# Rescheduling of the block boundary: next block's key projection and layernorm moved into the previous block's tail, four normalised-input buffers, separate residual load, thinner spread of the score tiles

A Trainium2 kernel in raw Bass, reviewed for correctness before it was run.

## The reference

~~~python
import numpy as np
import jax
import jax.numpy as jnp
def _softmax(x, axis=-1):
    return jax.nn.softmax(x, axis=axis)
def _gelu(x):
    return jax.nn.gelu(x, approximate=True)
def _silu(x):
    return jax.nn.silu(x)
def _sigmoid(x):
    return jax.nn.sigmoid(x)
def _layernorm(x, axis=-1, eps=1e-05):
    m = jnp.mean(x, axis=axis, keepdims=True)
    v = jnp.var(x, axis=axis, keepdims=True)
    return (x - m) / jnp.sqrt(v + eps)
def _scatter_add(tgt, idx, src, axis=0):
    return tgt.at[idx].add(src)
def _segment_sum(src, seg, n):
    return jax.ops.segment_sum(src, seg, n)
kernel_name = 'mk_xattn_ffn_d1_seqx_r4_6466b8'
def setup_inputs(seed: int=0):
    np.random.seed(seed)
    _w = jnp.asarray
    def _rec_inputs():
        import jax
        import jax.numpy as jnp
        _rk = jax.random.key(seed)
        x = 7.22e-05 + 1 * jax.random.normal(jax.random.fold_in(_rk, 1), (16, 128, 512), jnp.float32)
        _lenS = 128 - jax.random.randint(jax.random.fold_in(_rk, 7), (16,), 0, max(1, 128 // 4) + 1, jnp.int32)
        _lenS2 = 128 - jax.random.randint(jax.random.fold_in(_rk, 8), (16,), 0, max(1, 128 // 4) + 1, jnp.int32)
        _ctx_2048P = jax.random.normal(jax.random.fold_in(_rk, 11), (16, 16, 512), jnp.float32)
        _ctx_2048c = jax.random.dirichlet(jax.random.fold_in(_rk, 511), 0.3 * jnp.ones((16,), jnp.float32), (16, 128))
        _ctx_2048t = jnp.einsum('bsk,bkd->bsd', _ctx_2048c, _ctx_2048P)
        _ctx_2048t = _ctx_2048t * jax.lax.rsqrt(jnp.mean(jnp.square(_ctx_2048t)) + 1e-12) * 0.953939
        ctx_2048 = 4.13588e-05 + 0.999923 * (_ctx_2048t + 0.3 * jax.random.normal(jax.random.fold_in(_rk, 611), (16, 128, 512), jnp.float32))
        return (x, ctx_2048)
    x, ctx_2048 = _rec_inputs()
    def _L0_xattn_setup():
        import jax, jax.numpy as jnp
        import numpy as np
        import math
        EMBED = 512
        HEADS = 32
        GROUPS = 8
        GROUP_HEADS = HEADS // GROUPS
        HEAD_DIM = EMBED // HEADS
        B, S = (4, 256)
        key = jax.random.key(seed)
        ks = jax.random.split(key, 8)
        sc = 0.02
        return {'q': jax.random.normal(ks[0], (B, S, EMBED), jnp.float32), 'k': jax.random.normal(ks[1], (B, S, EMBED), jnp.float32), 'v': jax.random.normal(ks[2], (B, S, EMBED), jnp.float32), 'Wq': jax.random.normal(ks[3], (EMBED, EMBED), jnp.float32) * sc, 'Wk': jax.random.normal(ks[4], (GROUPS * HEAD_DIM, EMBED), jnp.float32) * sc, 'Wv': jax.random.normal(ks[5], (GROUPS * HEAD_DIM, EMBED), jnp.float32) * sc, 'Wfc': jax.random.normal(ks[6], (EMBED, EMBED), jnp.float32) * sc, 'bfc': jnp.zeros((EMBED,), jnp.float32)}
    _L0_xattn_all = _L0_xattn_setup()
    _L0_xattn_in = {k: v for k, v in _L0_xattn_all.items() if k in ('Wq', 'Wk', 'Wv', 'Wfc', 'bfc')}
    del _L0_xattn_all
    def _L0_ffn_setup():
        import jax, jax.numpy as jnp
        import numpy as np
        BF16 = jnp.bfloat16
        E4M3 = jnp.float8_e4m3fn
        FEATURES = 512
        HIDDEN = 2048
        B, S = (4, 512)
        def _qdot(x, w, out_dtype=BF16):
            return jnp.dot(x.astype(E4M3), w.astype(E4M3), preferred_element_type=out_dtype)
        key = jax.random.key(seed)
        k1, k2, k3 = jax.random.split(key, 3)
        x = jax.random.normal(k1, (B, S, FEATURES), dtype=BF16)
        w_gating = jax.random.normal(k2, (2, FEATURES, HIDDEN), dtype=jnp.float32) / np.sqrt(FEATURES)
        w_linear = jax.random.normal(k3, (HIDDEN, FEATURES), dtype=jnp.float32) / np.sqrt(HIDDEN)
        return {'x': x, 'w_gating': w_gating, 'w_linear': w_linear}
    _L0_ffn_all = _L0_ffn_setup()
    _L0_ffn_in = {k: v for k, v in _L0_ffn_all.items() if k in ('w_gating', 'w_linear')}
    del _L0_ffn_all
    return {'x': x, 'ctx_2048': ctx_2048, 'L0_xattn_Wq': _L0_xattn_in['Wq'], 'L0_xattn_Wk': _L0_xattn_in['Wk'], 'L0_xattn_Wv': _L0_xattn_in['Wv'], 'L0_xattn_Wfc': _L0_xattn_in['Wfc'], 'L0_xattn_bfc': _L0_xattn_in['bfc'], 'L0_ffn_w_gating': _L0_ffn_in['w_gating'], 'L0_ffn_w_linear': _L0_ffn_in['w_linear']}
def reference(x, ctx_2048, L0_xattn_Wq, L0_xattn_Wk, L0_xattn_Wv, L0_xattn_Wfc, L0_xattn_bfc, L0_ffn_w_gating, L0_ffn_w_linear):
    import jax
    import jax.numpy as jnp
    def _L0_xattn_ref(q, k, v, Wq, Wk, Wv, Wfc, bfc):
        import jax, jax.numpy as jnp
        import numpy as np
        import math
        EMBED = 512
        HEADS = 32
        GROUPS = 8
        GROUP_HEADS = HEADS // GROUPS
        HEAD_DIM = EMBED // HEADS
        B, S = (4, 256)
        N, S_, _ = q.shape
        qh = (q @ Wq.T).reshape(N, S_, HEADS, HEAD_DIM).transpose(0, 2, 1, 3)
        kh = (k @ Wk.T).reshape(N, S_, GROUPS, HEAD_DIM).transpose(0, 2, 1, 3)
        vh = (v @ Wv.T).reshape(N, S_, GROUPS, HEAD_DIM).transpose(0, 2, 1, 3)
        kh = jnp.repeat(kh, GROUP_HEADS, axis=1)
        vh = jnp.repeat(vh, GROUP_HEADS, axis=1)
        score = jnp.einsum('bhqd,bhkd->bhqk', qh, kh) / math.sqrt(HEAD_DIM)
        attn = jax.nn.softmax(score, axis=-1)
        out = jnp.einsum('bhqk,bhkd->bhqd', attn, vh)
        out = out.transpose(0, 2, 1, 3).reshape(N, S_, EMBED)
        return out @ Wfc.T + bfc
    def _L0_ffn_ref(x, w_gating, w_linear):
        import jax, jax.numpy as jnp
        import numpy as np
        BF16 = jnp.bfloat16
        E4M3 = jnp.float8_e4m3fn
        FEATURES = 512
        HIDDEN = 2048
        B, S = (4, 512)
        def _qdot(x, w, out_dtype=BF16):
            return jnp.dot(x.astype(E4M3), w.astype(E4M3), preferred_element_type=out_dtype)
        ff_gate = _qdot(x, w_gating[0])
        gate_value = jax.nn.gelu(ff_gate)
        ff1 = _qdot(x, w_gating[1])
        activations = gate_value * ff1
        outputs = _qdot(activations, w_linear)
        return outputs
    x = x + _L0_xattn_ref(_layernorm(x, axis=-1), ctx_2048, ctx_2048, L0_xattn_Wq, L0_xattn_Wk, L0_xattn_Wv, L0_xattn_Wfc, L0_xattn_bfc)
    x = x + _L0_ffn_ref(_layernorm(x, axis=-1), L0_ffn_w_gating, L0_ffn_w_linear)
    return x
_drawn_inputs = setup_inputs
def setup_inputs(seed=0):
    import zlib
    import numpy as np
    out = dict(_drawn_inputs(seed))
    spreads = {'L0_xattn_bfc': (0.0, 0.1)}
    factors = {'L0_xattn_Wq': 2.781, 'L0_xattn_Wk': 2.773}
    for name, (base, spread) in spreads.items():
        noise = np.random.default_rng([zlib.crc32(name.encode()), seed]).standard_normal(out[name].shape)
        drawn = base * np.exp(spread * noise) if base else spread * noise
        out[name] = jnp.asarray(drawn.astype(out[name].dtype))
    for name, factor in factors.items():
        out[name] = (out[name] * factor).astype(out[name].dtype)
    return out
~~~

## The kernel before

This version passed the check below.

Parts that the change does not touch are left out, as marked.

~~~python
from contextlib import ExitStack
import concourse.bass as bass
from concourse import mybir
F32 = mybir.dt.float32
F32R = mybir.dt.float32r
F16 = mybir.dt.float16
BF16 = mybir.dt.bfloat16
FP8 = mybir.dt.float8e4
ALU = mybir.AluOpType
ACT = mybir.ActivationFunctionType
AX_X = mybir.AxisListType.X
P = 128
D = 512
KT = D // P
BATCHES = 16
SEQ = 128
NB = 4
TOK = NB * SEQ
BLOCKS = BATCHES // NB
HEADS, GROUPS, HD = 32, 8, 16
HPG = HEADS // GROUPS
PAIRS = GROUPS // 2
HIDDEN = 2048
HT = HIDDEN // P
EPS = 1e-5
FP8_MAX = 240.0
NEG, ONE, QUARTER = -1.0, 1.0, HD ** -0.5
TILES = NB * GROUPS
LAG = 3
PBUF = LAG + 1
VPARTS = 3
VW = VPARTS * HD + 1
UHEADS = 2 * HPG
USES = HEADS // UHEADS
CHUNK = 1024
MAX_ROWS = 4
SROWS = 96
W_KV, W_Q, W_FC, W_GATE, W_LIN = 0, 1, 3, 5, 5 + HT
CHUNKS = W_LIN + HT // 2
W_EARLY = 8
LIN_PIECES = [(0, 0), (0, 2), (2, 4), (4, 6), (6, 8), (8, 11), (11, 14), (14, 16)]
SLOTS = TILES + LAG + 1
K_MOVES = PAIRS * 2 * 3
Q_MOVES = PAIRS * 3
SCORES_BESIDE = {3: [(0, 0), (0, 1)], 4: [(0, 2), (0, 3)], 5: [(0, 4), (0, 5)], 6: [(0, 6), (0, 7)],
                 8: [(1, 0)], 9: [(1, 1)], 10: [(1, 2)], 11: [(1, 3)], 12: [(1, 4)], 13: [(1, 5)],
                 14: [(1, 6)], 15: [(1, 7)]}
MAX_BESIDE = 8
def xattn_ffn_kernel(nc, x_d, ctx_d, w_d, bfc_d, out_d):
    ctx = ExitStack()
    with ctx:
        def sb(name, shape, dt):
            return ctx.enter_context(nc.sbuf_tensor(name, shape, dt))
        def shared(first, second):
            with ExitStack() as inner:
                a = [inner.enter_context(nc.sbuf_tensor(*s)) for s in first]
            b = [ctx.enter_context(nc.sbuf_tensor(*s)) for s in second]
            return a + b
        def sem(name):
            return ctx.enter_context(nc.semaphore(name))
# ... lines 61 to 74 left out
        cin = sb("cin", [P, KT, TOK], F32)
        cq = sb("cq", [P, 2, KT, TOK], F32R)
        xT, p32, phi, plo = shared(
            [("xT", [P, 2, KT, TOK], F32R)],
            [("p32", [P, PBUF, TOK], F32), ("phi", [P, PBUF, TOK], F16), ("plo", [P, PBUF, TOK], F16)])
        khl = sb("khl", [P, 2, TOK], F32R)
        xn, qs = shared([("xn", [P, 2, D], F32)], [("qs", [P, PAIRS, HPG, TOK], F32R)])
        ks = sb("ks", [P, PAIRS, 2, TOK], F32R)
        vt = sb("vt", [P, NB, GROUPS, VW], BF16)
        vhalf, vsum, vrest, gate, ff, prod = shared(
            [("vhalf", [P, NB, P], F32), ("vsum", [P, NB, P], F32), ("vrest", [P, NB, P], F32)],
            [("gate", [P, 2, TOK], BF16), ("ff", [P, 2, TOK], BF16), ("prod", [P, 2, TOK], BF16)])
        mx = sb("mx", [P, 2, PAIRS, HPG], F32)
# ... lines 88 to 100 left out
        mv2 = sb("mv2", [P, 2], F32)
        var2 = sb("var2", [P, 1], F32)
        rstd2 = sb("rstd2", [P, 1], F32)
        bank = [ctx.enter_context(nc.psum_tensor(f"bank{i}", [P, D], F32)) for i in range(8)]
        A, T, O, G = bank[0:2], bank[2:4], bank[4:6], bank[6:8]
        x_in = [sem(f"x_in{b}") for b in range(NB)]
        c_in = sem("c_in")
        w_in = [sem(f"w_in{i}") for i in range(2)]
        b_in = sem("b_in")
        k_stacked = sem("k_stacked")
        q_stacked = sem("q_stacked")
        m_stacked = [sem(f"m_stacked{i}") for i in range(2)]
        stored = [sem(f"stored{b}") for b in range(NB)]
# ... lines 114 to 140 left out
        def tok(b):
            return slice(b * SEQ, (b + 1) * SEQ)
        def is_first(t):
            return isinstance(t, int) and t == 0
        block = ctx.enter_context(nc.Block())
        @block.sync
        def _(sp):
            def load_chunk(c):
                if c >= 2:
                    sp.wait_ge(w_used, c - 1)
                sp.dma_start(stage[:, c % 2, :], w_d[c]).then_inc(w_in[c % 2], 16)
            def stack_k(t):
                sp.wait_ge(k_lo, t + 1)
                if is_first(t):
                    sp.wait_ge(zeroed, 1)
                for pair in range(PAIRS):
                    for par in range(2):
                        for slot, part in enumerate((0, 0, 1)):
                            src, dst = 32 * pair + HD * par, 32 * slot + HD * par
                            sp.dma_start(ks[dst:dst + HD, pair, par, :].bitcast(F32),
                                         khl[src:src + HD, part, :].bitcast(F32)).then_inc(k_stacked, 16)
            def stack_q(t, js):
                sp.wait_ge(q_lo, HPG * t + js.stop)
                for pair in range(PAIRS):
                    for slot, part in enumerate((0, 1, 0)):
                        sp.dma_start(qs[32 * slot:32 * slot + 32, pair, js, :].bitcast(F32),
                                     cq[32 * pair:32 * pair + 32, part, js, :].bitcast(F32)).then_inc(q_stacked, 16)
            def stack_max(t, i):
                sp.wait_ge(mrow_ok, NB * t + i + 1)
                n = PAIRS * HPG
                for r in range(MAX_ROWS):
                    sp.dma_start(qs[SROWS + r:SROWS + r + 1, :, :, tok(i)].rearrange("o a j k -> o (a j) k").bitcast(F32),
                                 mrow[r * n:(r + 1) * n, i % 2, :].bitcast(F32)).then_inc(m_stacked[i % 2], 16)
            def store(f, i):
                sp.wait_ge(out_ok, NB * f + i + 1)
                sp.dma_start(out_d[f, i], x1[:, i, :]).then_inc(stored[i], 16)
            def next_input(t, i):
                sp.wait_ge(xb_ok, NB * t + i + 1)
                sp.dma_start(xin[:, i, :], x_d[t + 1, i]).then_inc(x_in[i], 16)
            def moves(t, last):
                first = is_first(t)
                if not last:
                    sp.wait_ge(c_lo, KT * (t + 1))
                    sp.dma_start(cin[:, :, :], ctx_d[t + 1]).then_inc(c_in, 16)
                stack_k(t)
                if first:
                    stack_q(t, slice(0, HPG // 2))
                    stack_q(t, slice(HPG // 2, HPG))
                    for c in range(W_FC + 2, W_EARLY):
                        load_chunk(c)
                else:
                    stack_q(t, slice(0, HPG))
                stack_max(t, 0)
                if not first:
                    stack_max(t, 1)
                for n in range(SLOTS):
                    i, g = divmod(n, GROUPS)
                    if first and W_EARLY + n < CHUNKS:
                        load_chunk(W_EARLY + n)
                    if first and n == 2:
                        stack_max(t, 1)
                    if g == 2 and 1 <= i < NB - 1:
                        stack_max(t, i + 1)
                    if g == 2 and i and not first:
                        store(t - 1, i - 1)
                    if g == 6 and i and not last:
                        next_input(t, i - 1)
                if not last:
                    next_input(t, NB - 1)
            for b in range(2):
                sp.dma_start(xin[:, b, :], x_d[0, b]).then_inc(x_in[b], 16)
            load_chunk(W_KV)
            sp.dma_start(cin[:, :, :], ctx_d[0]).then_inc(c_in, 16)
            for b in range(2, NB):
                sp.dma_start(xin[:, b, :], x_d[0, b]).then_inc(x_in[b], 16)
            load_chunk(W_Q)
            sp.dma_start(bias[:, :], bfc_d.partition_broadcast(P)).then_inc(b_in, 16)
            for c in (W_Q + 1, W_FC, W_FC + 1):
                load_chunk(c)
# ... lines 220 to 225 left out
            for i in range(NB):
                sp.wait_ge(stored[i], 16 * BLOCKS)
        @block.tensor
        def _(pe):
            def three(out, a, b, first, last):
                pe.matmul(out, a[1], b[0], start=first, stop=False)
                pe.matmul(out, a[0], b[1], start=False, stop=False)
                return pe.matmul(out, a[0], b[0], start=False, stop=last)
            def project_k(t):
                if is_first(t):
                    pe.wait_ge(w_used, W_KV + 1)
                else:
                    pe.wait_ge(phi_ok, TILES * t)
                for k in range(KT):
                    pe.wait_ge(c_lo, KT * t + k + 1)
                    mm = three(T[0][:, :], [wk[:, p, k, :] for p in range(2)], [cq[:, p, k, :] for p in range(2)],
                               k == 0, k == KT - 1)
                mm.then_inc(k_done, 1)
            def project_v(t):
                if not is_first(t):
                    pe.wait_ge(orec_ok, NB * USES * t)
                for b in range(NB):
# ... lines 248 to 252 left out
                    if b % 2:
                        mm.then_inc(v_done, 1)
            def turn_x(t, b):
                pe.wait_ge(xn_ok, NB * t + b + 1)
                if b == 0 and not is_first(t):
                    pe.wait_ge(mrow_ok, NB * t)
                if b >= 2:
                    pe.wait_ge(xT_lo, NB * t + b - 1)
                if is_first(t) and b == 0:
                    pe.wait_ge(consts, 1)
                for k in range(KT):
                    mm = pe.transpose(A[b % 2][:, k * P:(k + 1) * P], xn[:, b % 2, k * P:(k + 1) * P], ident[:, :])
                mm.then_inc(xT_done, 1)
            def project_q(t, j):
                if j == 0:
                    pe.wait_ge(xT_lo, NB * t + NB)
                    if is_first(t):
                        pe.wait_ge(w_used, W_Q + 2)
                if j >= 2:
                    pe.wait_ge(q_lo, HPG * t + j - 1)
                for k in range(KT):
                    mm = three(A[j % 2][:, :], [wq[:, p, k, j * P:(j + 1) * P] for p in range(2)],
                               [xT[:, p, k, :] for p in range(2)], k == 0, k == KT - 1)
                mm.then_inc(q_done, 1)
            def scores(t, i, s):
                pair, j0 = s // 2, 2 * (s % 2)
                n = GROUPS * i + s
# ... lines 280 to 282 left out
                if n >= 2:
                    pe.wait_ge(max_ok, TILES * t + n - 1)
                if i and s == 1:
                    pe.wait_ge(mrow_ok, NB * t + i)
                for j in range(2):
                    mm = pe.matmul(A[(s + 1) % 2][:, 2 * SEQ * j:2 * SEQ * (j + 1)], qs[0:SROWS, pair, j0 + j, tok(i)],
                                   ks[0:SROWS, pair, :, tok(i)], start=True, stop=True)
                mm.then_inc(s_done, 1)
            def turn_max(t, i):
                pe.wait_ge(mneg_ok, NB * t + i + 1)
                pe.transpose(A[0][:, 0:P], mneg[:, :].bitcast(F32), ident[:, :]).then_inc(mT_done, 1)
            def scores_t(t, n):
                i, g = divmod(n, GROUPS)
# ... lines 296 to 299 left out
                if n >= 2:
                    pe.wait_ge(phi_ok, TILES * t + n - 1)
                pe.matmul(T[n % 2][:, :], ks[0:SROWS + MAX_ROWS, g // 2, g % 2, tok(i)],
                          qs[0:SROWS + MAX_ROWS, g // 2, :, tok(i)], start=True, stop=True).then_inc(st_done, 1)
            def weigh_values(t, n):
                i, g = divmod(n, GROUPS)
                m = n // 2
                pe.wait_ge(plo_ok, TILES * t + n + 1)
                if n == 0:
                    pe.wait_ge(v_ok, t + 1)
# ... lines 310 to 326 left out
            def project_out(t, i):
# ... lines 328 to 330 left out
                for k in range(KT):
                    mm = three(G[1][:, :], [aoT[:, p, k, :] for p in range(2)], [wfc[:, p, k, :] for p in range(2)],
                               k == 0, k == KT - 1)
                mm.then_inc(fc_done, 1)
            def turn_x2(t, i):
                pe.wait_ge(xn2_ok, NB * t + i + 1)
                for k in range(KT):
                    mm = pe.transpose(G[1][:, k * P:(k + 1) * P], xn2[:, k * P:(k + 1) * P], ident[:, :])
                mm.then_inc(x2T_done, 1)
            turn = pe.alloc_register("turn")
            def in_register(value):
# ... lines 342 to 345 left out
            def up(f, u):
                count = in_register(HT * f + u if u else NB * (f + 1))
                pe.wait_ge(w_used, W_LIN)
                pe.wait_ge(gate_ok if u else x2T_ok, count)
                for k in range(KT):
                    mm = pe.matmul(G[0][:, :], wgate8[:, u, k, 0, :], x2T[:, k, :], start=k == 0, stop=k == KT - 1)
                mm.then_inc(gate_done, 1)
                if u:
                    pe.wait_ge(w_used, W_LIN)
                    pe.wait_ge(ff_ok, count)
                for k in range(KT):
                    mm = pe.matmul(G[1][:, :], wgate8[:, u, k, 1, :], x2T[:, k, :], start=k == 0, stop=k == KT - 1)
                mm.then_inc(ff_done, 1)
            def down(f, i, lo, hi):
                if lo == hi:
                    return
                if lo == 0:
                    count = in_register(NB * f + i if i else HT * (f + 1))
                    pe.wait_ge(w_used, CHUNKS)
                    pe.wait_ge(y_ok if i else act_ok, count)
                for h in range(lo, hi):
                    mm = pe.matmul(G[0][:, :], act8[:, h, tok(i)], wlin8[:, h, :], start=h == 0, stop=h == HT - 1)
                if hi == HT:
                    mm.then_inc(lin_done, 1)
            def step(t, last):
                first = is_first(t)
                if first:
                    turn_x(t, 0)
                    turn_x(t, 1)
                project_k(t)
                if not first:
                    turn_out(t - 1, NB - 1)
                project_v(t)
                turn_x(t, 2)
                if not first:
                    project_out(t - 1, NB - 1)
                turn_x(t, 3)
                project_q(t, 0)
                if not first:
                    turn_x2(t - 1, NB - 1)
                for j in range(1, HPG):
                    project_q(t, j)
                for u in range(HT):
                    if not first:
                        up(t - 1, u)
                    if u == MAX_BESIDE:
                        turn_max(t, 0)
                    for i, s in SCORES_BESIDE.get(u, []):
                        scores(t, i, s)
                for n in range(SLOTS):
                    i, g = divmod(n, GROUPS)
                    if g == 0 and i + 1 < NB:
                        turn_max(t, i + 1)
                    if i + 2 < NB:
                        scores(t, i + 2, g)
                    if n < TILES:
                        scores_t(t, n)
                    if not first and n < TILES:
                        down(t - 1, i, *LIN_PIECES[g])
                    if 0 <= n - LAG < TILES:
                        weigh_values(t, n - LAG)
                    if g == 4 and 1 <= i < NB:
                        turn_out(t, i - 1)
                    if g == 6 and 1 <= i < NB:
                        project_out(t, i - 1)
                    if g == 1 and i >= 2:
                        turn_x2(t, i - 2)
                    if n == TILES + 2 and not last:
                        turn_x(t + 1, 0)
                if not last:
                    turn_x(t + 1, 1)
            step(0, False)
            with pe.Fori(1, BLOCKS - 1) as t:
                step(t, False)
            step(BLOCKS - 1, True)
            f = BLOCKS - 1
            turn_out(f, NB - 1)
# ... lines 423 to 429 left out
        def _(act):
            def weight_hi(c, pairs):
# ... lines 432 to 434 left out
                ins.then_inc(w_hi, 1)
            def context_hi(t, k):
                if k == 0:
                    act.wait_ge(c_in, 16 * (t + 1))
# ... lines 439 to 446 left out
            def values_hi(t):
                act.wait_ge(v_sum, 2 * t + 2)
                act.copy(vt[:, :, :, 0:HD], vsum[:, :, :].rearrange("p b (g d) -> p b g d", g=GROUPS)).then_inc(v_hi, 1)
            def values_mid(t):
                act.wait_ge(v_rest, t + 1)
                act.copy(vt[:, :, :, HD:2 * HD],
                         vrest[:, :, :].rearrange("p b (g d) -> p b g d", g=GROUPS)).then_inc(v_mid, 1)
            def xT_high(t, b):
                act.wait_ge(xT_done, NB * t + b + 1)
                if b == 0 and not is_first(t):
                    act.wait_ge(pv_done, TILES * t)
                act.copy(xT[:, 0, :, tok(b)], A[b % 2][:, :].rearrange("p (k n) -> p k n", k=KT)).then_inc(xT_hi, 1)
            def keys_hi(t):
# ... lines 460 to 469 left out
            def weights(t, n):
# ... lines 471 to 474 left out
                if n >= PBUF:
                    act.wait_ge(pv_done, TILES * t + n - PBUF + 1)
                act.activation(phi[:, n % PBUF, :], T[n % 2][:, :], ACT.Exp, scale=QUARTER).then_inc(phi_ok, 1)
            def out_hi(t, i):
# ... lines 479 to 485 left out
            def up_out(f, u):
# ... lines 487 to 489 left out
                if u == 0:
                    act.wait_ge(v_ok, f + 2 if not (isinstance(f, int) and f == BLOCKS - 1) else BLOCKS)
                act.copy(gate[:, u % 2, :], G[0][:, :]).then_inc(gate_ok, 1)
                act.wait_ge(ff_done, HT * f + u + 1)
# ... lines 494 to 509 left out
                weight_hi(c, [(w[:, 0, 2 * h:2 * h + 2, :], stage[:, c % 2, :].rearrange("p (k n) -> p k n", k=2))])
            def step(t, last):
                first = is_first(t)
                if first:
                    for k in range(KT):
                        context_hi(t, k)
                xT_high(t, 0)
                xT_high(t, 1)
                if first:
                    square_hi(W_Q, wq, 0)
                    square_hi(W_Q + 1, wq, 1)
                keys_hi(t)
                if not first:
                    out_hi(t - 1, NB - 1)
                values_half(t)
                xT_high(t, 2)
                xT_high(t, 3)
                values_hi(t)
                values_mid(t)
                if first:
                    select_rows()
                queries_hi(t, 0)
# ... lines 532 to 539 left out
                    if not first:
                        up_out(t - 1, u)
                    if u == MAX_BESIDE:
                        max_rows(t, 0)
                for n in range(SLOTS):
                    i, g = divmod(n, GROUPS)
                    if g == 0 and i + 1 < NB:
                        max_rows(t, i + 1)
                    if g == 0 and i and not first:
                        down_out(t - 1, i - 1)
                    if n < TILES:
                        weights(t, n)
                    if g == 4 and 1 <= i < NB:
                        out_hi(t, i - 1)
                    if g == 1 and i >= 2:
                        x2_out(t, i - 2)
                    if TILES - KT <= n < TILES and not last:
                        context_hi(t + 1, n - TILES + KT)
            half = KT * P
            weight_hi(W_KV, [(wk[:, 0, :, :], stage[:, 0, 0:half].rearrange("p (k n) -> p k n", k=KT)),
                             (wv[:, :, 0, :], stage[:, 0, half:2 * half].rearrange("p (k n) -> p k n", k=KT))])
            step(0, False)
            with act.Fori(1, BLOCKS - 1) as t:
                step(t, False)
# ... lines 564 to 572 left out
        def _(dve):
# ... lines 574 to 592 left out
            def chunk(c):
                if c < W_GATE:
                    square_lo(c, wfc, c - W_FC)
                else:
                    weight_fp8(c)
            def context_lo(t, k):
                dve.wait_ge(c_hi, KT * t + k + 1)
                low(cq[:, 1, k, :], cin[:, k, :], cq[:, 0, k, :]).then_inc(c_lo, 1)
            turn = dve.alloc_register("turn")
            def norm_stats(t, b):
                count = NB * t + b + 1
                dve.wait_ge(x_in[b], 16 * (t + 1))
                dve.bn_stats(bn1[:, b, :], xin[:, b, :]).then_inc(stat1, 1)
                if not isinstance(count, int):
                    dve.reg_mov(turn, count)
                    count = turn
                dve.wait_ge(consts, 1)
                dve.wait_ge(stat1, count)
                dve.bn_aggr(mv1[:, b, :], bn1[:, b, :]).then_inc(mv1_ok, 1)
                dve.wait_ge(mv1_ok, count)
                dve.tensor_scalar(var1[:, b:b + 1], mv1[:, b, 1:2], EPS, None, ALU.add).then_inc(var1_ok, 1)
            def norm_apply(t, b):
                dve.wait_ge(rstd1_ok, NB * t + b + 1)
                if b >= 2:
                    dve.wait_ge(xT_done, NB * t + b - 1)
                elif b == 0 and not is_first(t):
                    dve.wait_ge(st_done, TILES * t)
                dve.tensor_scalar(xn[:, b % 2, :], xin[:, b, :], mv1[:, b, 0:1], rstd1[:, b:b + 1],
                                  ALU.subtract, ALU.mult).then_inc(xn_ok, 1)
            def keys_lo(t):
                dve.wait_ge(k_hi, t + 1)
                low(khl[:, 1, :], T[0][:, :], khl[:, 0, :]).then_inc(k_lo, 1)
            def values_sum(t):
                for h in range(2):
                    dve.wait_ge(v_half, 2 * t + h + 1)
                    dve.tensor_tensor(vsum[:, 2 * h:2 * h + 2, :],
                                      O[h][:, :].rearrange("p (b a n) -> p b a n", b=2, a=2)[:, :, 0, :],
                                      vhalf[:, 2 * h:2 * h + 2, :], ALU.add).then_inc(v_sum, 1)
            def xT_low(t, b):
                dve.wait_ge(xT_hi, NB * t + b + 1)
                low(xT[:, 1, :, tok(b)], A[b % 2][:, :].rearrange("p (k n) -> p k n", k=KT),
                    xT[:, 0, :, tok(b)]).then_inc(xT_lo, 1)
            def queries_lo(t, j):
                dve.wait_ge(q_hi, HPG * t + j + 1)
                low(cq[:, 1, j, :], A[j % 2][:, :], cq[:, 0, j, :]).then_inc(q_lo, 1)
            def maxima(t, i, s):
                pair, j0 = s // 2, 2 * (s % 2)
                dve.wait_ge(s_done, TILES * t + GROUPS * i + s + 1)
                dve.tensor_reduce(mx[:, :, pair, j0:j0 + 2].rearrange("p a j -> p j a"),
                                  A[(s + 1) % 2][:, :].rearrange("p (j a k) -> p j a k", j=2, a=2),
                                  AX_X, ALU.max).then_inc(max_ok, 1)
            def negated(t, i):
                flat = mx[:, :, :, :].rearrange("p a r j -> p (a r j)")
                dve.wait_ge(max_ok, TILES * t + GROUPS * (i + 1))
                dve.tensor_scalar(mneg[:, 0:HEADS], flat, NEG, None, ALU.mult).then_inc(mhi_ok, 1)
                dve.wait_ge(mhi_ok, NB * t + i + 1)
                dve.scalar_tensor_tensor(mneg[:, HEADS:2 * HEADS], flat, NEG, mneg[:, 0:HEADS].bitcast(F32),
                                         ALU.mult, ALU.subtract).then_inc(mneg_ok, 1)
            def sums(t, m):
                b = m % 2
                o = O[b][:, 0:UHEADS * VW].rearrange("p (h c) -> p h c", h=UHEADS)
                dve.wait_ge(pv_done, TILES * t + 2 * m + 2)
                dve.tensor_reduce(osum[:, b, :].rearrange("p (h d) -> p h d", h=UHEADS),
                                  o[:, :, 0:VPARTS * HD].rearrange("p h (a d) -> p h d a", a=VPARTS),
                                  AX_X, ALU.add).then_inc(osum_ok, 1)
                dve.reciprocal(orec[:, b, :].rearrange("p (h o) -> p h o", o=1), o[:, :, VW - 1:VW]).then_inc(orec_ok, 1)
            def divide(t, m):
# ... lines 660 to 671 left out
            def residual(t, i):
                dve.wait_ge(fc_done, NB * t + i + 1)
                dve.wait_ge(xb_ok, NB * t + i + 1)
                dve.tensor_tensor(x1[:, i, :], x1[:, i, :], G[1][:, :], ALU.add).then_inc(x1_ok, 1)
                dve.wait_ge(x1_ok, NB * t + i + 1)
                dve.bn_stats(bn2[:, :], x1[:, i, :]).then_inc(stat2, 1)
                dve.wait_ge(consts, 1)
                dve.wait_ge(stat2, NB * t + i + 1)
                dve.bn_aggr(mv2[:, :], bn2[:, :]).then_inc(mv2_ok, 1)
                dve.wait_ge(mv2_ok, NB * t + i + 1)
                dve.tensor_scalar(var2[:, :], mv2[:, 1:2], EPS, None, ALU.add).then_inc(var2_ok, 1)
            def norm2_apply(t, i):
                dve.wait_ge(rstd2_ok, NB * t + i + 1)
                dve.tensor_scalar(xn2[:, :], x1[:, i, :], mv2[:, 0:1], rstd2[:, 0:1],
                                  ALU.subtract, ALU.mult).then_inc(xn2_ok, 1)
            def product(f, u):
                dve.wait_ge(gelu_ok, HT * f + u + 1)
# ... lines 689 to 696 left out
            def finish(f, i):
                dve.wait_ge(y_ok, NB * f + i + 1)
                dve.tensor_tensor(x1[:, i, :], x1[:, i, :], y[:, :], ALU.add).then_inc(out_ok, 1)
            def step(t, last):
                first = is_first(t)
                if first:
                    for b in range(2):
                        norm_stats(t, b)
                    for b in range(2):
                        norm_apply(t, b)
                    keys_values_lo()
                    for k in range(KT):
                        context_lo(t, k)
                xT_low(t, 0)
                xT_low(t, 1)
                if first:
                    square_lo(W_Q, wq, 0)
                    square_lo(W_Q + 1, wq, 1)
                keys_lo(t)
                if not first:
                    out_lo(t - 1, NB - 1)
                norm_stats(t, 2)
                norm_apply(t, 2)
                values_sum(t)
                xT_low(t, 2)
                if not first:
                    residual(t - 1, NB - 1)
                norm_stats(t, 3)
                norm_apply(t, 3)
                if not first:
                    norm2_apply(t - 1, NB - 1)
                xT_low(t, 3)
                for j in range(HPG):
                    queries_lo(t, j)
                if first:
                    for c in range(W_FC, W_EARLY):
                        chunk(c)
                for u in range(HT):
                    if not first:
# ... lines 736 to 744 left out
                for n in range(SLOTS):
                    i, g = divmod(n, GROUPS)
                    m, odd = divmod(n - LAG - 2, 2)
                    dividing = not odd and 0 <= m < NB * USES
                    if dividing:
                        sums(t, m)
                    if i + 2 < NB:
                        maxima(t, i + 2, g)
                    if dividing:
                        divide(t, m)
                    if g == GROUPS - 1 and i + 2 < NB:
                        negated(t, i + 2)
                    if first and W_EARLY + n < CHUNKS:
                        chunk(W_EARLY + n)
                    if g == 1 and i and not first:
                        finish(t - 1, i - 1)
                    if g == 5 and 1 <= i < NB:
                        out_lo(t, i - 1)
                    if g == 7 and 1 <= i < NB:
                        residual(t, i - 1)
                    if g == 0 and i >= 2:
                        norm2_apply(t, i - 2)
                    if not last:
                        if n in (22, 30):
                            norm_stats(t + 1, (n - 22) // 8)
                        if TILES - KT <= n < TILES:
                            context_lo(t + 1, n - TILES + KT)
                        if n in (TILES, TILES + 2):
                            norm_apply(t + 1, (n - TILES) // 2)
            half = KT * P
            kv = [stage[:, 0, h * half:(h + 1) * half].rearrange("p (k n) -> p k n", k=KT) for h in range(2)]
            def keys_values_lo():
                weight_lo(W_KV, [(wk[:, 1, :, :], kv[0], wk[:, 0, :, :]), (wv[:, :, 1, :], kv[1], wv[:, :, 0, :])])
            step(0, False)
            with dve.Fori(1, BLOCKS - 1) as t:
# ... lines 780 to 793 left out
        def _(pool):
            def rstd(dst, var, n):
                return pool.tensor_tensor(dst, var, half_neg[:, 0:n], ALU.pow)
            def norm_rstd(t, b):
                pool.wait_ge(var1_ok, NB * t + b + 1)
                rstd(rstd1[:, b:b + 1], var1[:, b:b + 1], 1).then_inc(rstd1_ok, 1)
            def norm2_rstd(t, i):
                pool.wait_ge(var2_ok, NB * t + i + 1)
                rstd(rstd2[:, :], var2[:, :], 1).then_inc(rstd2_ok, 1)
            def values_parts(t):
                def part(n):
                    return vt[:, :, :, n * HD:(n + 1) * HD]
                rest = vrest[:, :, :].rearrange("p b (g d) -> p b g d", g=GROUPS)
                pool.wait_ge(v_hi, t + 1)
                pool.tensor_tensor(rest, vsum[:, :, :].rearrange("p b (g d) -> p b g d", g=GROUPS), part(0),
                                   ALU.subtract).then_inc(v_rest, 1)
                pool.wait_ge(v_mid, t + 1)
                pool.tensor_tensor(part(2), rest, part(1), ALU.subtract).then_inc(v_ok, 1)
            def weights_lo(t, n):
                pool.wait_ge(phi_ok, TILES * t + n + 1)
                pool.tensor_tensor(plo[:, n % PBUF, :], p32[:, n % PBUF, :], phi[:, n % PBUF, :],
                                   ALU.subtract).then_inc(plo_ok, 1)
            def add_bias(t, i):
                if is_first(t):
                    pool.wait_ge(x_in[i], 16)
                else:
                    pool.wait_ge(stored[i], 16 * t)
                pool.tensor_tensor(x1[:, i, :], xin[:, i, :], bias[:, :], ALU.add).then_inc(xb_ok, 1)
            def step(t, last):
                first = is_first(t)
                if first:
                    norm_rstd(t, 0)
                    norm_rstd(t, 1)
                norm_rstd(t, 2)
                if not first:
                    norm2_rstd(t - 1, NB - 1)
                norm_rstd(t, 3)
                values_parts(t)
                for n in range(SLOTS):
                    i, g = divmod(n, GROUPS)
                    if n < TILES:
                        weights_lo(t, n)
                    if g == 5 and 1 <= i < NB:
                        add_bias(t, i - 1)
                    if g == 7 and 1 <= i < NB:
                        norm2_rstd(t, i - 1)
                    if n in (22, 30) and not last:
                        norm_rstd(t + 1, (n - 22) // 8)
                add_bias(t, NB - 1)
            pool.memset(ident[:, :], 0.0).then_inc(filled, 1)
            pool.memset(max_sel[:, :, :], 0.0).then_inc(filled, 1)
            pool.memset(mneg[:, :].bitcast(F32), 0.0)
            pool.memset(vt[:, :, :, VW - 1:VW], 1.0)
            pool.memset(half_neg[:, :], -0.5)
            pool.wait_ge(filled, 2)
            pool.affine_select(out=ident[:, :], in_=ident[:, :], compare_op=ALU.not_equal, fill=1.0, base=0,
                               pattern=[[-1, P]], channel_multiplier=1).then_inc(filled, 1)
            pool.wait_ge(filled, 3)
            rows = max_sel[SROWS:P, :, :]
            pool.affine_select(out=rows, in_=rows, compare_op=ALU.not_equal, fill=1.0, base=0,
                               pattern=[[-1, 2], [0, P]], channel_multiplier=1).then_inc(filled, 1)
            pool.wait_ge(filled, 4)
            pool.affine_select(out=rows, in_=rows, compare_op=ALU.not_equal, fill=1.0, base=-2,
                               pattern=[[-1, 2], [0, P]], channel_multiplier=1).then_inc(consts, 1)
            pool.wait_ge(consts, 1)
            pool.memset(ks[:, :, :, :].bitcast(F32), 0.0).then_inc(zeroed, 1)
            pool.wait_ge(b_in, 16)
            step(0, False)
            with pool.Fori(1, BLOCKS - 1) as t:
# ... lines 863 to 865 left out
def kernel(**inputs):
# ... lines 867 to 889 left out
    args = [nc.dram_tensor(k, v.shape, mybir.dt.from_np(v.dtype), kind="ExternalInput").ap() for k, v in arrays.items()]
    out = nc.dram_tensor("out", (BLOCKS, NB, SEQ, D), F32, kind="ExternalOutput").ap()
# ... lines 892 to 895 left out
~~~

## The change

The change fills idle engine time where one block of four batches hands over to the next. Context splitting, layernorm, the key projection and the first x transpose of block t+1 now run in the late slots of block t, with one `xn` buffer per batch. The residual is loaded from DRAM straight into `x1`, so `xin` is free for prefetch as soon as the normalised copy exists. Score tiles and row-maximum transposes are spread by slot tables instead of a fixed two-batch lead.

~~~diff
--- before.py
+++ after.py
@@ -41,12 +41,18 @@
 LIN_PIECES = [(0, 0), (0, 2), (2, 4), (4, 6), (6, 8), (8, 11), (11, 14), (14, 16)]
 SLOTS = TILES + LAG + 1
 K_MOVES = PAIRS * 2 * 3
 Q_MOVES = PAIRS * 3
-SCORES_BESIDE = {3: [(0, 0), (0, 1)], 4: [(0, 2), (0, 3)], 5: [(0, 4), (0, 5)], 6: [(0, 6), (0, 7)],
-                 8: [(1, 0)], 9: [(1, 1)], 10: [(1, 2)], 11: [(1, 3)], 12: [(1, 4)], 13: [(1, 5)],
-                 14: [(1, 6)], 15: [(1, 7)]}
-MAX_BESIDE = 8
+SCORES_BESIDE = {5: [(0, 0), (0, 1)], 6: [(0, 2), (0, 3)], 7: [(0, 4), (0, 5)], 8: [(0, 6), (0, 7)],
+                 10: [(1, 0)], 11: [(1, 1)], 12: [(1, 2)], 13: [(1, 3)], 14: [(1, 4)], 15: [(1, 5)]}
+SCORES_IN_SLOT = {0: (1, 6), 1: (1, 7)}
+SCORES_IN_SLOT.update({2 + s: (2, s) for s in range(GROUPS)})
+SCORES_IN_SLOT.update({11 + s: (3, s) for s in range(GROUPS)})
+MAX_BESIDE = 10
+MAX_IN_SLOT = {2: 1, 11: 2, 20: 3}
+CONTEXT_IN_SLOT = {20: 0, 22: 1, 24: 2, 26: 3}
+STATS_IN_SLOT = {21: 0, 23: 1, 25: 2, 27: 3}
+K_SLOT = TILES + 1
 def xattn_ffn_kernel(nc, x_d, ctx_d, w_d, bfc_d, out_d):
     ctx = ExitStack()
     with ctx:
         def sb(name, shape, dt):
@@ -77,9 +83,9 @@
         xT, p32, phi, plo = shared(
             [("xT", [P, 2, KT, TOK], F32R)],
             [("p32", [P, PBUF, TOK], F32), ("phi", [P, PBUF, TOK], F16), ("plo", [P, PBUF, TOK], F16)])
         khl = sb("khl", [P, 2, TOK], F32R)
-        xn, qs = shared([("xn", [P, 2, D], F32)], [("qs", [P, PAIRS, HPG, TOK], F32R)])
+        xn, qs = shared([("xn", [P, NB, D], F32)], [("qs", [P, PAIRS, HPG, TOK], F32R)])
         ks = sb("ks", [P, PAIRS, 2, TOK], F32R)
         vt = sb("vt", [P, NB, GROUPS, VW], BF16)
         vhalf, vsum, vrest, gate, ff, prod = shared(
             [("vhalf", [P, NB, P], F32), ("vsum", [P, NB, P], F32), ("vrest", [P, NB, P], F32)],
@@ -103,8 +109,9 @@
         rstd2 = sb("rstd2", [P, 1], F32)
         bank = [ctx.enter_context(nc.psum_tensor(f"bank{i}", [P, D], F32)) for i in range(8)]
         A, T, O, G = bank[0:2], bank[2:4], bank[4:6], bank[6:8]
         x_in = [sem(f"x_in{b}") for b in range(NB)]
+        x1_in = [sem(f"x1_in{b}") for b in range(NB)]
         c_in = sem("c_in")
         w_in = [sem(f"w_in{i}") for i in range(2)]
         b_in = sem("b_in")
         k_stacked = sem("k_stacked")
@@ -174,10 +181,14 @@
             def store(f, i):
                 sp.wait_ge(out_ok, NB * f + i + 1)
                 sp.dma_start(out_d[f, i], x1[:, i, :]).then_inc(stored[i], 16)
             def next_input(t, i):
-                sp.wait_ge(xb_ok, NB * t + i + 1)
+                sp.wait_ge(xn_ok, NB * t + i + 1)
                 sp.dma_start(xin[:, i, :], x_d[t + 1, i]).then_inc(x_in[i], 16)
+            def residual_input(t, i):
+                if not is_first(t):
+                    sp.wait_ge(stored[i], 16 * t)
+                sp.dma_start(x1[:, i, :], x_d[t, i]).then_inc(x1_in[i], 16)
             def moves(t, last):
                 first = is_first(t)
                 if not last:
                     sp.wait_ge(c_lo, KT * (t + 1))
@@ -189,25 +200,23 @@
                     for c in range(W_FC + 2, W_EARLY):
                         load_chunk(c)
                 else:
                     stack_q(t, slice(0, HPG))
+                if not last:
+                    for b in range(NB):
+                        next_input(t, b)
                 stack_max(t, 0)
-                if not first:
-                    stack_max(t, 1)
                 for n in range(SLOTS):
                     i, g = divmod(n, GROUPS)
                     if first and W_EARLY + n < CHUNKS:
                         load_chunk(W_EARLY + n)
-                    if first and n == 2:
-                        stack_max(t, 1)
-                    if g == 2 and 1 <= i < NB - 1:
-                        stack_max(t, i + 1)
+                    if n - 1 in MAX_IN_SLOT:
+                        stack_max(t, MAX_IN_SLOT[n - 1])
                     if g == 2 and i and not first:
                         store(t - 1, i - 1)
-                    if g == 6 and i and not last:
-                        next_input(t, i - 1)
-                if not last:
-                    next_input(t, NB - 1)
+                    if g == 4 and 1 <= i < NB:
+                        residual_input(t, i - 1)
+                residual_input(t, NB - 1)
             for b in range(2):
                 sp.dma_start(xin[:, b, :], x_d[0, b]).then_inc(x_in[b], 16)
             load_chunk(W_KV)
             sp.dma_start(cin[:, :, :], ctx_d[0]).then_inc(c_in, 16)
@@ -260,9 +269,9 @@
                     pe.wait_ge(xT_lo, NB * t + b - 1)
                 if is_first(t) and b == 0:
                     pe.wait_ge(consts, 1)
                 for k in range(KT):
-                    mm = pe.transpose(A[b % 2][:, k * P:(k + 1) * P], xn[:, b % 2, k * P:(k + 1) * P], ident[:, :])
+                    mm = pe.transpose(A[b % 2][:, k * P:(k + 1) * P], xn[:, b, k * P:(k + 1) * P], ident[:, :])
                 mm.then_inc(xT_done, 1)
             def project_q(t, j):
                 if j == 0:
                     pe.wait_ge(xT_lo, NB * t + NB)
@@ -370,17 +379,18 @@
             def step(t, last):
                 first = is_first(t)
                 if first:
                     turn_x(t, 0)
-                    turn_x(t, 1)
-                project_k(t)
-                if not first:
+                turn_x(t, 1)
+                if first:
+                    project_k(t)
+                else:
                     turn_out(t - 1, NB - 1)
+                turn_x(t, 2)
                 project_v(t)
-                turn_x(t, 2)
+                turn_x(t, 3)
                 if not first:
                     project_out(t - 1, NB - 1)
-                turn_x(t, 3)
                 project_q(t, 0)
                 if not first:
                     turn_x2(t - 1, NB - 1)
                 for j in range(1, HPG):
@@ -393,12 +403,12 @@
                     for i, s in SCORES_BESIDE.get(u, []):
                         scores(t, i, s)
                 for n in range(SLOTS):
                     i, g = divmod(n, GROUPS)
-                    if g == 0 and i + 1 < NB:
-                        turn_max(t, i + 1)
-                    if i + 2 < NB:
-                        scores(t, i + 2, g)
+                    if n in MAX_IN_SLOT:
+                        turn_max(t, MAX_IN_SLOT[n])
+                    if n in SCORES_IN_SLOT:
+                        scores(t, *SCORES_IN_SLOT[n])
                     if n < TILES:
                         scores_t(t, n)
                     if not first and n < TILES:
                         down(t - 1, i, *LIN_PIECES[g])
@@ -407,14 +417,14 @@
                     if g == 4 and 1 <= i < NB:
                         turn_out(t, i - 1)
                     if g == 6 and 1 <= i < NB:
                         project_out(t, i - 1)
-                    if g == 1 and i >= 2:
+                    if g == 2 and i >= 2:
                         turn_x2(t, i - 2)
-                    if n == TILES + 2 and not last:
-                        turn_x(t + 1, 0)
+                    if n == K_SLOT and not last:
+                        project_k(t + 1)
                 if not last:
-                    turn_x(t + 1, 1)
+                    turn_x(t + 1, 0)
             step(0, False)
             with pe.Fori(1, BLOCKS - 1) as t:
                 step(t, False)
             step(BLOCKS - 1, True)
@@ -512,18 +522,19 @@
                 first = is_first(t)
                 if first:
                     for k in range(KT):
                         context_hi(t, k)
-                xT_high(t, 0)
-                xT_high(t, 1)
                 if first:
+                    xT_high(t, 0)
+                    xT_high(t, 1)
                     square_hi(W_Q, wq, 0)
                     square_hi(W_Q + 1, wq, 1)
-                keys_hi(t)
-                if not first:
+                    keys_hi(t)
+                else:
+                    xT_high(t, 1)
                     out_hi(t - 1, NB - 1)
+                xT_high(t, 2)
                 values_half(t)
-                xT_high(t, 2)
                 xT_high(t, 3)
                 values_hi(t)
                 values_mid(t)
                 if first:
@@ -542,20 +553,24 @@
                     if u == MAX_BESIDE:
                         max_rows(t, 0)
                 for n in range(SLOTS):
                     i, g = divmod(n, GROUPS)
-                    if g == 0 and i + 1 < NB:
-                        max_rows(t, i + 1)
+                    if n in MAX_IN_SLOT:
+                        max_rows(t, MAX_IN_SLOT[n])
                     if g == 0 and i and not first:
                         down_out(t - 1, i - 1)
                     if n < TILES:
                         weights(t, n)
                     if g == 4 and 1 <= i < NB:
                         out_hi(t, i - 1)
-                    if g == 1 and i >= 2:
+                    if g == 2 and i >= 2:
                         x2_out(t, i - 2)
-                    if TILES - KT <= n < TILES and not last:
-                        context_hi(t + 1, n - TILES + KT)
+                    if n in CONTEXT_IN_SLOT and not last:
+                        context_hi(t + 1, CONTEXT_IN_SLOT[n])
+                    if n == K_SLOT and not last:
+                        keys_hi(t + 1)
+                if not last:
+                    xT_high(t + 1, 0)
             half = KT * P
             weight_hi(W_KV, [(wk[:, 0, :, :], stage[:, 0, 0:half].rearrange("p (k n) -> p k n", k=KT)),
                              (wv[:, :, 0, :], stage[:, 0, half:2 * half].rearrange("p (k n) -> p k n", k=KT))])
             step(0, False)
@@ -612,13 +627,11 @@
                 dve.wait_ge(mv1_ok, count)
                 dve.tensor_scalar(var1[:, b:b + 1], mv1[:, b, 1:2], EPS, None, ALU.add).then_inc(var1_ok, 1)
             def norm_apply(t, b):
                 dve.wait_ge(rstd1_ok, NB * t + b + 1)
-                if b >= 2:
-                    dve.wait_ge(xT_done, NB * t + b - 1)
-                elif b == 0 and not is_first(t):
+                if b == 0 and not is_first(t):
                     dve.wait_ge(st_done, TILES * t)
-                dve.tensor_scalar(xn[:, b % 2, :], xin[:, b, :], mv1[:, b, 0:1], rstd1[:, b:b + 1],
+                dve.tensor_scalar(xn[:, b, :], xin[:, b, :], mv1[:, b, 0:1], rstd1[:, b:b + 1],
                                   ALU.subtract, ALU.mult).then_inc(xn_ok, 1)
             def keys_lo(t):
                 dve.wait_ge(k_hi, t + 1)
                 low(khl[:, 1, :], T[0][:, :], khl[:, 0, :]).then_inc(k_lo, 1)
@@ -706,28 +719,30 @@
                         norm_apply(t, b)
                     keys_values_lo()
                     for k in range(KT):
                         context_lo(t, k)
-                xT_low(t, 0)
-                xT_low(t, 1)
-                if first:
+                    for b in range(2, NB):
+                        norm_stats(t, b)
+                    for b in range(2, NB):
+                        norm_apply(t, b)
+                    xT_low(t, 0)
+                    xT_low(t, 1)
                     square_lo(W_Q, wq, 0)
                     square_lo(W_Q + 1, wq, 1)
-                keys_lo(t)
-                if not first:
+                    keys_lo(t)
+                else:
+                    xT_low(t, 1)
                     out_lo(t - 1, NB - 1)
-                norm_stats(t, 2)
-                norm_apply(t, 2)
+                xT_low(t, 2)
                 values_sum(t)
-                xT_low(t, 2)
+                xT_low(t, 3)
                 if not first:
                     residual(t - 1, NB - 1)
-                norm_stats(t, 3)
-                norm_apply(t, 3)
-                if not first:
+                    queries_lo(t, 0)
                     norm2_apply(t - 1, NB - 1)
-                xT_low(t, 3)
-                for j in range(HPG):
+                else:
+                    queries_lo(t, 0)
+                for j in range(1, HPG):
                     queries_lo(t, j)
                 if first:
                     for c in range(W_FC, W_EARLY):
                         chunk(c)
@@ -747,31 +762,36 @@
                     m, odd = divmod(n - LAG - 2, 2)
                     dividing = not odd and 0 <= m < NB * USES
                     if dividing:
                         sums(t, m)
-                    if i + 2 < NB:
-                        maxima(t, i + 2, g)
+                    if n in SCORES_IN_SLOT:
+                        b, s = SCORES_IN_SLOT[n]
+                        maxima(t, b, s)
                     if dividing:
                         divide(t, m)
-                    if g == GROUPS - 1 and i + 2 < NB:
-                        negated(t, i + 2)
+                    if n in SCORES_IN_SLOT and s == GROUPS - 1:
+                        negated(t, b)
                     if first and W_EARLY + n < CHUNKS:
                         chunk(W_EARLY + n)
                     if g == 1 and i and not first:
                         finish(t - 1, i - 1)
                     if g == 5 and 1 <= i < NB:
                         out_lo(t, i - 1)
                     if g == 7 and 1 <= i < NB:
                         residual(t, i - 1)
-                    if g == 0 and i >= 2:
+                    if g == 1 and i >= 2:
                         norm2_apply(t, i - 2)
                     if not last:
-                        if n in (22, 30):
-                            norm_stats(t + 1, (n - 22) // 8)
-                        if TILES - KT <= n < TILES:
-                            context_lo(t + 1, n - TILES + KT)
-                        if n in (TILES, TILES + 2):
-                            norm_apply(t + 1, (n - TILES) // 2)
+                        if n in STATS_IN_SLOT:
+                            norm_stats(t + 1, STATS_IN_SLOT[n])
+                        if n in CONTEXT_IN_SLOT:
+                            context_lo(t + 1, CONTEXT_IN_SLOT[n])
+                        if n >= TILES:
+                            norm_apply(t + 1, n - TILES)
+                        if n == K_SLOT + 1:
+                            keys_lo(t + 1)
+                if not last:
+                    xT_low(t + 1, 0)
             half = KT * P
             kv = [stage[:, 0, h * half:(h + 1) * half].rearrange("p (k n) -> p k n", k=KT) for h in range(2)]
             def keys_values_lo():
                 weight_lo(W_KV, [(wk[:, 1, :, :], kv[0], wk[:, 0, :, :]), (wv[:, :, 1, :], kv[1], wv[:, :, 0, :])])
@@ -799,47 +819,44 @@
                 rstd(rstd1[:, b:b + 1], var1[:, b:b + 1], 1).then_inc(rstd1_ok, 1)
             def norm2_rstd(t, i):
                 pool.wait_ge(var2_ok, NB * t + i + 1)
                 rstd(rstd2[:, :], var2[:, :], 1).then_inc(rstd2_ok, 1)
-            def values_parts(t):
-                def part(n):
-                    return vt[:, :, :, n * HD:(n + 1) * HD]
+            def values_rest(t):
                 rest = vrest[:, :, :].rearrange("p b (g d) -> p b g d", g=GROUPS)
                 pool.wait_ge(v_hi, t + 1)
-                pool.tensor_tensor(rest, vsum[:, :, :].rearrange("p b (g d) -> p b g d", g=GROUPS), part(0),
-                                   ALU.subtract).then_inc(v_rest, 1)
+                pool.tensor_tensor(rest, vsum[:, :, :].rearrange("p b (g d) -> p b g d", g=GROUPS),
+                                   vt[:, :, :, 0:HD], ALU.subtract).then_inc(v_rest, 1)
+            def values_low(t):
+                rest = vrest[:, :, :].rearrange("p b (g d) -> p b g d", g=GROUPS)
                 pool.wait_ge(v_mid, t + 1)
-                pool.tensor_tensor(part(2), rest, part(1), ALU.subtract).then_inc(v_ok, 1)
+                pool.tensor_tensor(vt[:, :, :, 2 * HD:3 * HD], rest, vt[:, :, :, HD:2 * HD],
+                                   ALU.subtract).then_inc(v_ok, 1)
             def weights_lo(t, n):
                 pool.wait_ge(phi_ok, TILES * t + n + 1)
                 pool.tensor_tensor(plo[:, n % PBUF, :], p32[:, n % PBUF, :], phi[:, n % PBUF, :],
                                    ALU.subtract).then_inc(plo_ok, 1)
             def add_bias(t, i):
-                if is_first(t):
-                    pool.wait_ge(x_in[i], 16)
-                else:
-                    pool.wait_ge(stored[i], 16 * t)
-                pool.tensor_tensor(x1[:, i, :], xin[:, i, :], bias[:, :], ALU.add).then_inc(xb_ok, 1)
+                pool.wait_ge(x1_in[i], 16 * (t + 1))
+                pool.tensor_tensor(x1[:, i, :], x1[:, i, :], bias[:, :], ALU.add).then_inc(xb_ok, 1)
             def step(t, last):
                 first = is_first(t)
                 if first:
-                    norm_rstd(t, 0)
-                    norm_rstd(t, 1)
-                norm_rstd(t, 2)
+                    for b in range(NB):
+                        norm_rstd(t, b)
+                values_rest(t)
                 if not first:
                     norm2_rstd(t - 1, NB - 1)
-                norm_rstd(t, 3)
-                values_parts(t)
+                values_low(t)
                 for n in range(SLOTS):
                     i, g = divmod(n, GROUPS)
                     if n < TILES:
                         weights_lo(t, n)
-                    if g == 5 and 1 <= i < NB:
+                    if g == 6 and 1 <= i < NB:
                         add_bias(t, i - 1)
                     if g == 7 and 1 <= i < NB:
                         norm2_rstd(t, i - 1)
-                    if n in (22, 30) and not last:
-                        norm_rstd(t + 1, (n - 22) // 8)
+                    if n in STATS_IN_SLOT and not last:
+                        norm_rstd(t + 1, STATS_IN_SLOT[n])
                 add_bias(t, NB - 1)
             pool.memset(ident[:, :], 0.0).then_inc(filled, 1)
             pool.memset(max_sel[:, :, :], 0.0).then_inc(filled, 1)
             pool.memset(mneg[:, :].bitcast(F32), 0.0)
~~~

## The check

The check is the build for the chip, then a run in the instruction-level simulator with its race detector on. The run must end, and the outputs must be finite and agree with the reference within bounds. The ways it can end:

A. it passes
B. a data race: two accesses to the same memory (SBUF, PSUM or DRAM) that nothing orders, a PSUM bank conflict among them
C. a semaphore race: a wait that different increments can meet, or an increment or clear that is not ordered with a wait and can change what the wait sees
D. deadlock or hang: instructions wait on each other for ever, whether the build finds the cycle, the simulator stops, or the run times out
E. NaN or inf turns up in an output or on the way
F. wrong values: finite, but they differ from the reference by more than the check allows
G. a read of memory that was never written or still holds another tile's data, or an access out of bounds
H. the build refuses the kernel: no space, an operand or instruction that the hardware rules do not allow, or a check of the builder such as low-precision accumulation
I. the chip stops the program with an error

## The review, before the run

Lines left out of the listing are taken to be consistent with the visible ones.

**xn over qs.** `xn` grows to 8 KiB and now covers all of `qs[:, 0, 0:4, :]`. The first overwrite, `norm_apply(t+1, 0)` in slot 32, waits `st_done >= TILES*(t+1)`. All `scores` and `scores_t` of block t have finished by then, and b = 1..3 follow on the same engine. In the other direction, `stack_q` waits `q_lo`. That follows `project_q`, which follows all four `turn_x` in PE order. Safe.

**xT over p32/phi/plo.** `xT_high(t+1, 0)` now ends step t. It waits `pv_done >= 32(t+1)`, and every `weigh_values` waited on `plo_ok`, so Pool and PE are done with the region. `xT_low` follows through `xT_hi`. Safe.

**Early project_k(t+1), slot 33.**
- It overwrites T[0] after `phi_ok >= 32(t+1)`, so both exponentials have read the bank.
- `cq` is rewritten in slots 20–26. The `stack_q` reads finished before the scores, and `c_lo` orders the projection.
- `ks` is rewritten only after `k_lo`. That follows `k_done`, which follows `scores_t(t, 31)` on PE; matmuls complete in program order (the Trainium skill, TensorE page).
- `khl` is protected by the same chain through `k_stacked`.
- `project_v(t+1)` still precedes `project_q`, so the queries do not overwrite context early.

**x1.** `residual_input(t, i)` waits `stored[i] >= 16*t`. The matching store is two SP slots earlier (10/12, 18/20, 26/28, and 34/end). `add_bias` waits `x1_in[i] >= 16*(t+1)`, then `xb_ok` gates `residual`. The next increment of `x1_in[i]` comes only after that block is stored, so no wait can be met by another transfer.

**xin.** The only readers left are `bn_stats` and `norm_apply`, so `next_input` waiting on `xn_ok` is sufficient. Each `x_in[b]` reaches 16(t+1) once per block.

**Score tables.**
- Slots 5–8 beside the FFN hold (0,0..7) and 10–15 hold (1,0..5). Loop slots 0–1 hold (1,6..7), 2–9 hold (2,*), and 11–18 hold (3,*). That is 32 tiles, in the order the counters require.
- `negated` falls in loop slots 1, 9 and 18, and `turn_max` in 2, 11 and 20.
- Each `turn_max(t,i)` precedes `scores(t,i+1,0)`, so the single `mneg` is not overwritten early. A[0] is protected by the `mrow_ok` wait at s == 1.
- `stack_max` runs in SP slots 3, 12 and 21, before the uses in 8, 16 and 24. The reuse of `m_stacked[i%2]` follows the PE wait for the earlier set.

**Deadlock.**
- Pool's `add_bias` in slot 14 needs SP slot 12. That needs `finish` in DVE slot 9 and `max_rows` in ACT slot 11; neither needs later Pool work. The same distance holds at 22 and 30.
- In the tail, PE slot 33 needs `phi_ok` from ACT slot 31 and `c_lo` from DVE slot 26. DVE slot 34 then needs ACT slot 33.
- At step start, `queries_lo(t, 0)` now precedes `norm2_apply`, while PE runs `project_q(0)` before `turn_x2`. These orders agree.
- `values_rest` precedes `norm2_rstd`, so `values_mid` never waits on the residual.
- In block 0, the `load_chunk` waits trail the DVE chunks by two slots, so the moved `stack_max(0, 1)` is reached.

**Counts.** `rstd1_ok`, `var1_ok`, `xn_ok` and `xT_done` each advance four per block in batch order. The last step creates no work for block 4.

**Second layernorm.** `norm2_apply` and `turn_x2` each move one slot later. They still precede the next `residual` (g == 7) and `turn_out` (g == 4), so `xn2`, `mv2` and G[1] keep their order.

**Numerics.** The arithmetic is unchanged: `x + bias`, then attention. The dtypes of the new DMA match on both sides.

**Least trust.** The unseen DVE loop beside the FFN must issue `negated` from the (i, s) pair and not at a fixed u. `negated(t, 1)` at u = 15 would now wait for maxima that come later on the same engine. Register use of the wait expressions inside `Fori` is the other unseen point, though the shorter score lead should reduce it.

Chances: A 83%, B 5%, C 2%, D 4%, E 1%, F 1%, G 1%, H 2%, I 1%.

Forecast: A

## The result

The version passed the check.

## Which parts matter

Each of these was run through the same check:

- the change without its part at lines 178 to 264 (from `sp.wait_ge(xb_ok, NB * t + i + 1)`) of the kernel before: deadlocked ("DeadlockException: Deadlock detected! / simulate(): machine quiescent with 50 timeline(s) still parked — deadlock: /   core 0 I-172: parked on SemWait { wait: SyncWait { sync_type: semaphore, id: 149, ant_name: Some("xb_ok"), wait_mode: sem_ge_imm, wait_value: Some(1), wait_reg: None }, receive_overhead_ns: 0 }")

## Why

The whole version passed. One variant was run, and the code explains its stop.

**The residual load and its producer.** Pool's `add_bias` now starts with `pool.wait_ge(x1_in[i], 16 * (t + 1))`. The only increment of `x1_in` is in `residual_input` on the SP queue, which lies in the part that was left out. In that variant Pool reaches `add_bias(0, 0)` in slot 14 of step 0 and waits for a count that nothing raises.

`xb_ok` then stays at 0. The visible code has two instructions that wait for `xb_ok >= 1`: the old `next_input(0, 0)`, in SP slot 14, and `residual(0, 0)`, in DVE slot 15. In that DVE slot `chunk(23)` comes first, and its load is issued in SP slot 15, behind the prefetch. The message shows such a wait with value 1 but does not name its engine. This is a missing producer, not a cycle. The variant also keeps `xn[:, b % 2, ...]` in `turn_x`, which would transpose batches 0 and 1 again for 2 and 3. The deadlock hid that.

In the full version each `x1_in[i]` gains 16 per block. The load into `x1` waits on `stored[i]` at `16 * t`. SP issues the matching store earlier: slots 10, 18, 26 and 34 against 12, 20, 28 and the end of the loop.

**The prefetch.** `next_input` waits `sp.wait_ge(xn_ok, NB * t + i + 1)`. Had it kept `xb_ok` in its new place, SP would park before `residual_input(t, 0)`, while Pool's `add_bias(t, 0)` waits for that load: a real cycle (not run).

**xn over qs.** Four `xn` buffers take 8 KiB, exactly `qs` pair 0. `norm_apply(t + 1, 0)` waits `dve.wait_ge(st_done, TILES * t)`, called with `t + 1`, so every score tile of the old block has been computed. Slots 33 to 35 follow on the same engine. The wait is stronger than the overlap needs: pair 0 is last read by `scores_t(t, 25)`, and `residual(t, 2)` in DVE slot 31 has already waited for `project_out(t, 2)`, which PE issues in slot 30.

**Early key projection.** `project_k(t + 1)` in slot 33 waits `pe.wait_ge(phi_ok, TILES * t)` with its own `t`, so T[0] has been read for the last time. New `ks` moves wait on `k_lo`, which follows `k_done`, and that follows `scores_t(t, 31)` in slot 31 on PE. `K_SLOT` below 31 would make PE wait for exponentials of tiles it had not yet issued (not run).

**Bank A.** `turn_x(t + 1, 0)` writes A[0] after `pe.wait_ge(mrow_ok, NB * t)`, again with `t + 1`. The last `turn_max`, in slot 20, comes after all maxima, so A[1] is free for batch 1 too.

**Score tables.** The visible tables cover 32 tiles in counter order. `negated` runs in slots 1, 9 and 18, before `turn_max` in 2, 11 and 20. The guard `n in SCORES_IN_SLOT and s == GROUPS - 1` matters: `s` keeps the value 7 in slot 10 and from slot 19 on, and without the first half of the guard `mneg_ok` would be raised too often (not run).

**Not settled.** The other parts were not left out one at a time. Some waits on reuse of `cq`, `khl` and bank O stand in lines left out of the listing. For these, only the pass of the whole speaks.

## On a chip

The pass does not show that the new schedule is faster or that the chip's timing agrees; no chip run or timing is shown. For the new loads, the Trainium skill's DMA page asks for one semaphore per buffer in flight and a wait for the full count of 16, and the code's `x1_in[i]` and `x_in[i]` keep to that.

## The review in hindsight

The forecast was right. The step that the variant run bears on is the `x1` paragraph together with the deadlock item "Pool's `add_bias` in slot 14 needs SP slot 12". It named the one producer and one consumer of `x1_in[i]` and placed both by slot. The variant run confirms the dependence: without the SP side, `xb_ok` is never raised.

The place given least trust is closed by the pass. The beside-FFN loop on DVE is unchanged, and a `negated(t, 1)` fixed at u = 15 would have waited for maxima (1, 6) and (1, 7) that now come later on the same engine. It must therefore follow the table.

One real flaw: "the shorter score lead should reduce it", said of registers in the wait expressions, rests on no line. It was a guess and did not affect the letter.

## What to carry to other kernels

When a consumer is moved to a new semaphore, find the instruction that raises it and place both in code order, slot by slot. The run without the SP part stopped because `x1_in` had a waiter and no increment. When a wait is kept but its DMA moves earlier in a queue, check that the increment does not depend on a later entry of that same queue. Give each buffer in flight its own DMA semaphore and wait for the full count.
